# First full version of the hand-synchronised hybrid block kernel: split-precision attention A, ternary FFN, rotary attention B, second FFN, looped over the batch

A Trainium2 kernel in raw Bass, reviewed for correctness before it was run.

## The reference

~~~python
import numpy as np
import jax
import jax.numpy as jnp
def _softmax(x, axis=-1):
    return jax.nn.softmax(x, axis=axis)
def _gelu(x):
    return jax.nn.gelu(x, approximate=True)
def _silu(x):
    return jax.nn.silu(x)
def _sigmoid(x):
    return jax.nn.sigmoid(x)
def _layernorm(x, axis=-1, eps=1e-05):
    m = jnp.mean(x, axis=axis, keepdims=True)
    v = jnp.var(x, axis=axis, keepdims=True)
    return (x - m) / jnp.sqrt(v + eps)
def _scatter_add(tgt, idx, src, axis=0):
    return tgt.at[idx].add(src)
def _segment_sum(src, seg, n):
    return jax.ops.segment_sum(src, seg, n)
kernel_name = 'mk_hybrid_d1_jaxref_r4_74d2f4'
def setup_inputs(seed: int=0):
    np.random.seed(seed)
    _w = jnp.asarray
    def _L0_attn_a_setup():
        import jax, jax.numpy as jnp
        import numpy as np
        import math
        INPUT_WIDTH = 256
        KEY_WIDTH = 64
        VALUE_WIDTH = 64
        NUM_HEADS = 16
        key = jax.random.key(seed)
        k_x, k_q, k_k, k_v, k_p = jax.random.split(key, 5)
        n, s = (2, 512)
        scale = 1.0 / math.sqrt(INPUT_WIDTH)
        X = jax.random.normal(k_x, (n, s, INPUT_WIDTH), dtype=jnp.float32)
        Wq = jax.random.uniform(k_q, (INPUT_WIDTH, NUM_HEADS * KEY_WIDTH), jnp.float32, -scale, scale)
        Wk = jax.random.uniform(k_k, (INPUT_WIDTH, NUM_HEADS * KEY_WIDTH), jnp.float32, -scale, scale)
        Wv = jax.random.uniform(k_v, (INPUT_WIDTH, NUM_HEADS * VALUE_WIDTH), jnp.float32, -scale, scale)
        p_scale = 1.0 / math.sqrt(NUM_HEADS * VALUE_WIDTH)
        Wpost = jax.random.uniform(k_p, (NUM_HEADS * VALUE_WIDTH, INPUT_WIDTH), jnp.float32, -p_scale, p_scale)
        return {'X': X, 'Wq': Wq, 'Wk': Wk, 'Wv': Wv, 'Wpost': Wpost}
    _L0_attn_a_in = _L0_attn_a_setup()
    def _L0_attn_b_setup():
        import jax, jax.numpy as jnp
        import numpy as np
        NUM_HEADS = 16
        EMBED_DIM = 256
        HEAD_DIM = EMBED_DIM // NUM_HEADS
        ROPE_BASE = 10000.0
        def _split_heads(x):
            B, T, _ = x.shape
            return x.reshape(B, T, NUM_HEADS, HEAD_DIM).transpose(0, 2, 1, 3)
        def _rope(q, k):
            T = q.shape[-2]
            half = HEAD_DIM // 2
            dtype = q.dtype
            pos = jnp.arange(T, dtype=dtype)[:, None]
            idx = jnp.arange(half, dtype=dtype)[None, :]
            inv_freq = 1.0 / ROPE_BASE ** (idx / jnp.asarray(half, dtype))
            angles = pos * inv_freq
            sin = jnp.sin(angles)[None, None]
            cos = jnp.cos(angles)[None, None]
            def rot(x):
                x1, x2 = jnp.split(x, 2, axis=-1)
                return jnp.concatenate([x1 * cos - x2 * sin, x1 * sin + x2 * cos], axis=-1)
            return (rot(q), rot(k))
        key = jax.random.key(seed)
        ks = jax.random.split(key, 5)
        B, T, D = (2, 512, EMBED_DIM)
        s = 1.0 / np.sqrt(D)
        return {'x': jax.random.normal(ks[0], (B, T, D), jnp.float32), 'wq_w': jax.random.normal(ks[1], (D, D), jnp.float32) * s, 'wq_b': jnp.zeros((D,), jnp.float32), 'wk_w': jax.random.normal(ks[2], (D, D), jnp.float32) * s, 'wk_b': jnp.zeros((D,), jnp.float32), 'wv_w': jax.random.normal(ks[3], (D, D), jnp.float32) * s, 'wv_b': jnp.zeros((D,), jnp.float32), 'wo_w': jax.random.normal(ks[4], (D, D), jnp.float32) * s, 'wo_b': jnp.zeros((D,), jnp.float32)}
    _L0_attn_b_in = _L0_attn_b_setup()
    def _L0_ffn_setup():
        import jax, jax.numpy as jnp
        import numpy as np
        EPS = 1e-05
        def _quantize(W):
            gamma = jnp.mean(jnp.abs(W))
            return jnp.clip(jnp.round(W / (gamma + EPS)), -1.0, 1.0)
        key = jax.random.key(seed)
        k_x, k_w1, k_b1, k_w2, k_b2 = jax.random.split(key, 5)
        n_embd = 256
        d_ff = 4 * n_embd
        B, S = (4, 1024)
        bound1 = 1.0 / np.sqrt(n_embd)
        bound2 = 1.0 / np.sqrt(d_ff)
        x = jax.random.normal(k_x, (B, S, n_embd), dtype=jnp.float32)
        W1 = jax.random.uniform(k_w1, (d_ff, n_embd), jnp.float32, -bound1, bound1)
        b1 = jax.random.uniform(k_b1, (d_ff,), jnp.float32, -bound1, bound1)
        W2 = jax.random.uniform(k_w2, (n_embd, d_ff), jnp.float32, -bound2, bound2)
        b2 = jax.random.uniform(k_b2, (n_embd,), jnp.float32, -bound2, bound2)
        return {'x': x, 'W1': W1, 'b1': b1, 'W2': W2, 'b2': b2}
    _L0_ffn_in = _L0_ffn_setup()
    _d = {'L0_attn_a_X': _L0_attn_a_in['X'], 'L0_attn_a_Wq': _L0_attn_a_in['Wq'], 'L0_attn_a_Wk': _L0_attn_a_in['Wk'], 'L0_attn_a_Wv': _L0_attn_a_in['Wv'], 'L0_attn_a_Wpost': _L0_attn_a_in['Wpost'], 'L0_attn_b_wq_w': _L0_attn_b_in['wq_w'], 'L0_attn_b_wq_b': _L0_attn_b_in['wq_b'], 'L0_attn_b_wk_w': _L0_attn_b_in['wk_w'], 'L0_attn_b_wk_b': _L0_attn_b_in['wk_b'], 'L0_attn_b_wv_w': _L0_attn_b_in['wv_w'], 'L0_attn_b_wv_b': _L0_attn_b_in['wv_b'], 'L0_attn_b_wo_w': _L0_attn_b_in['wo_w'], 'L0_attn_b_wo_b': _L0_attn_b_in['wo_b'], 'L0_ffn_W1': _L0_ffn_in['W1'], 'L0_ffn_b1': _L0_ffn_in['b1'], 'L0_ffn_W2': _L0_ffn_in['W2'], 'L0_ffn_b2': _L0_ffn_in['b2']}
    _x0 = _d['L0_attn_a_X']
    _d['L0_attn_a_X'] = jax.random.normal(jax.random.fold_in(jax.random.key(seed), 1), (16, 512, 256), dtype=_x0.dtype)
    del _x0
    return _d
def reference(L0_attn_a_X, L0_attn_a_Wq, L0_attn_a_Wk, L0_attn_a_Wv, L0_attn_a_Wpost, L0_attn_b_wq_w, L0_attn_b_wq_b, L0_attn_b_wk_w, L0_attn_b_wk_b, L0_attn_b_wv_w, L0_attn_b_wv_b, L0_attn_b_wo_w, L0_attn_b_wo_b, L0_ffn_W1, L0_ffn_b1, L0_ffn_W2, L0_ffn_b2):
    def _L0_attn_a_ref(X, Wq, Wk, Wv, Wpost):
        import jax, jax.numpy as jnp
        import numpy as np
        import math
        INPUT_WIDTH = 256
        KEY_WIDTH = 64
        VALUE_WIDTH = 64
        NUM_HEADS = 16
        n, s, _ = X.shape
        Q = (X @ Wq).reshape(n, s, NUM_HEADS, KEY_WIDTH)
        K = (X @ Wk).reshape(n, s, NUM_HEADS, KEY_WIDTH)
        V = (X @ Wv).reshape(n, s, NUM_HEADS, VALUE_WIDTH)
        inv_sqrt_d = 1.0 / math.sqrt(KEY_WIDTH)
        raw_attn = jnp.einsum('bshe,bthe->bsth', Q, K * inv_sqrt_d)
        attn = jax.nn.softmax(raw_attn, axis=2)
        A = jnp.einsum('bsth,bthe->bshe', attn, V).reshape(n, s, NUM_HEADS * VALUE_WIDTH)
        A = jax.nn.gelu(A, approximate=False)
        P = A @ Wpost
        return X + P
    def _L0_attn_b_ref(x, wq_w, wq_b, wk_w, wk_b, wv_w, wv_b, wo_w, wo_b):
        import jax, jax.numpy as jnp
        import numpy as np
        NUM_HEADS = 16
        EMBED_DIM = 256
        HEAD_DIM = EMBED_DIM // NUM_HEADS
        ROPE_BASE = 10000.0
        def _split_heads(x):
            B, T, _ = x.shape
            return x.reshape(B, T, NUM_HEADS, HEAD_DIM).transpose(0, 2, 1, 3)
        def _rope(q, k):
            T = q.shape[-2]
            half = HEAD_DIM // 2
            dtype = q.dtype
            pos = jnp.arange(T, dtype=dtype)[:, None]
            idx = jnp.arange(half, dtype=dtype)[None, :]
            inv_freq = 1.0 / ROPE_BASE ** (idx / jnp.asarray(half, dtype))
            angles = pos * inv_freq
            sin = jnp.sin(angles)[None, None]
            cos = jnp.cos(angles)[None, None]
            def rot(x):
                x1, x2 = jnp.split(x, 2, axis=-1)
                return jnp.concatenate([x1 * cos - x2 * sin, x1 * sin + x2 * cos], axis=-1)
            return (rot(q), rot(k))
        B, T, D = x.shape
        q = _split_heads(x @ wq_w + wq_b)
        k = _split_heads(x @ wk_w + wk_b)
        v = _split_heads(x @ wv_w + wv_b)
        q, k = _rope(q, k)
        scale = HEAD_DIM ** (-0.5)
        logits = jnp.einsum('bhqd,bhkd->bhqk', q, k) * scale
        attn = jax.nn.softmax(logits, axis=-1)
        y = jnp.einsum('bhqk,bhkd->bhqd', attn, v)
        y = y.transpose(0, 2, 1, 3).reshape(B, T, D)
        return y @ wo_w + wo_b
    def _L0_ffn_ref(x, W1, b1, W2, b2):
        import jax, jax.numpy as jnp
        import numpy as np
        EPS = 1e-05
        def _quantize(W):
            gamma = jnp.mean(jnp.abs(W))
            return jnp.clip(jnp.round(W / (gamma + EPS)), -1.0, 1.0)
        Wq1 = _quantize(W1)
        Wq2 = _quantize(W2)
        h = jax.nn.relu(jnp.einsum('bsd,fd->bsf', x, Wq1) + b1)
        out = jnp.einsum('bsf,df->bsd', h, Wq2) + b2
        return out
    x = L0_attn_a_X
    x = x + _L0_attn_a_ref(_layernorm(x, axis=-1), L0_attn_a_Wq, L0_attn_a_Wk, L0_attn_a_Wv, L0_attn_a_Wpost)
    x = x + _L0_ffn_ref(_layernorm(x, axis=-1), L0_ffn_W1, L0_ffn_b1, L0_ffn_W2, L0_ffn_b2)
    x = x + _L0_attn_b_ref(_layernorm(x, axis=-1), L0_attn_b_wq_w, L0_attn_b_wq_b, L0_attn_b_wk_w, L0_attn_b_wk_b, L0_attn_b_wv_w, L0_attn_b_wv_b, L0_attn_b_wo_w, L0_attn_b_wo_b)
    x = x + _L0_ffn_ref(_layernorm(x, axis=-1), L0_ffn_W1, L0_ffn_b1, L0_ffn_W2, L0_ffn_b2)
    return x
_drawn_inputs = setup_inputs
def setup_inputs(seed=0):
    import zlib
    import numpy as np
    out = dict(_drawn_inputs(seed))
    spreads = {'L0_attn_b_wq_b': (0.0, 0.8),
     'L0_attn_b_wk_b': (0.0, 0.8),
     'L0_attn_b_wv_b': (0.0, 2.0),
     'L0_attn_b_wo_b': (0.0, 2.0)}
    factors = {'L0_attn_a_Wq': 8.0,
     'L0_attn_a_Wk': 8.0,
     'L0_attn_a_Wv': 8.0,
     'L0_attn_a_Wpost': 8.0,
     'L0_attn_b_wq_w': 8.0,
     'L0_attn_b_wk_w': 8.0,
     'L0_attn_b_wv_w': 8.0,
     'L0_attn_b_wo_w': 8.0,
     'L0_ffn_b1': 8.0,
     'L0_ffn_b2': 200.0}
    for name, (base, spread) in spreads.items():
        noise = np.random.default_rng([zlib.crc32(name.encode()), seed]).standard_normal(out[name].shape)
        drawn = base * np.exp(spread * noise) if base else spread * noise
        out[name] = jnp.asarray(drawn.astype(out[name].dtype))
    for name, factor in factors.items():
        out[name] = (out[name] * factor).astype(out[name].dtype)
    return out
~~~

## The kernel

A first version; none has passed the check yet.

The kernel keeps all weights resident in SBUF and runs the whole four-layer block for one batch element per trip of a device loop, with every cross-engine dependency within a trip carried by a named semaphore. Projections and scores use float32r matmuls on hi/lo split operands, so that the sharp softmaxes keep close to fp32 accuracy. FFN weights are quantised once to exact ternary values, and the activations are split the same way. Scores, maxima, exponentials, transposes and value products form a software pipeline over half-sequence units, and one 102 KiB arena is reused from phase to phase.

~~~python
import concourse.bass as bass
from concourse import mybir
from contextlib import ExitStack
def hybrid_block_kernel(nc, X, WQ, WK, WV, WPOST, WB, BQK, BV, WO, BO, W1T, B1, W2T, B2, COS, SIN, OUT):
    F32, F32R = mybir.dt.float32, mybir.dt.float32r
    ALU = mybir.AluOpType
    ACT = mybir.ActivationFunctionType
    AX = mybir.AxisListType
    P = 128
    BATCH, S, D = X.shape
    TB = S // P
    KT = D // P
    DA = WQ.shape[1]
    H = 16
    HA = DA // H
    HB = D // H
    PAIRS = H // 2
    FF = W1T.shape[1]
    FT = FF // P
    QUADS = H // 4
    EPS = 1e-5
    SCALE_A = float(HA) ** -0.5
    SCALE_B = float(HB) ** -0.5
    UNITS = 2 * H
    HS = S // 2
    ctx = ExitStack()
    with ctx:
        KB = 1024
        def sb(name, shape, dt=F32):
            return ctx.enter_context(nc.sbuf_tensor(name, shape, dt))
        wa_hi = sb("wa_hi", [P, KT, 3 * DA], F32R)
        wa_lo = sb("wa_lo", [P, KT, 3 * DA], F32R)
        wpost = sb("wpost", [P, DA // P, D])
        w1 = sb("w1", [P, KT, FF], F32R)
        w2 = sb("w2", [P, FT, D], F32R)
        wb_hi = sb("wb_hi", [P, KT, 3 * D], F32R)
        wb_lo = sb("wb_lo", [P, KT, 3 * D], F32R)
        wo = sb("wo", [P, QUADS, D])
        cos = sb("cos", [P, S])
        sin = sb("sin", [P, S])
        bqk = sb("bqk", [P, 4])
        bqk_raw = sb("bqk_raw", [P, 4])
        b1 = sb("b1", [P, FT])
        bv_rows = sb("bv_rows", [P, D])
        bo_rows = sb("bo_rows", [P, D])
        b2_rows = sb("b2_rows", [P, D])
        ident = sb("ident", [P, P])
        gamma = sb("gamma", [P, 2])
        half_gamma = sb("half_gamma", [P, 2, 2])
        abs_sum = sb("abs_sum", [P, 2])
        x = sb("x", [P, TB, D])
        stats = sb("stats", [P, TB, 6])
        mean_var = sb("mean_var", [P, TB, 2])
        rstd = sb("rstd", [P, TB])
        minus_half = sb("minus_half", [P, TB])
        neg_max = sb("neg_max", [P, 4, 2])
        sums = sb("sums", [P, 2, 4 * TB])
        recip = sb("recip", [P, 2, 4 * TB])
        arena = sb("arena", [P, 102 * KB // 4])
        ARENA = nc.lookup_mloc(arena).addr
        def at(name, kb, shape, dt=F32):
            return nc.alloc_sbuf_tensor_at(name, shape, dt, offset=ARENA + kb * KB)
        xh = at("xh", 0, [P, KT, S], F32R)
        xl = at("xl", 4, [P, KT, S], F32R)
        xn = at("xn", 8, [P, TB, D])
        v_a = at("v_a", 12, [P, TB, DA])
        heads_a = at("heads_a", 28, [P, PAIRS, S])
        stack_a = at("stack_a", 44, [P, 2, 2, 3, S], F32R)
        et_a = at("et_a", 68, [P, 4, TB, HS])
        e_a = at("e_a", 84, [P, 2, 2, S])
        raw_a = at("raw_a", 92, [P, 4, S], F32R)
        rs = at("rs", 100, [P, S])
        h32 = at("h32", 12, [P, 2, S])
        h_hi = at("h_hi", 68, [P, FT, S], F32R)
        h_lo = at("h_lo", 84, [P, FT, S], F32R)
        v_b = at("v_b", 12, [P, TB, H, 32])
        k_stack = at("k_stack", 20, [P, H, S], F32R)
        q_stack = at("q_stack", 52, [P, PAIRS, S], F32R)
        qk_flat = at("qk_flat", 68, [P, 4, S])
        rope_hl = at("rope_hl", 76, [P, 2, 2, 2, S], F32R)
        rot = at("rot", 92, [P, 4, S])
        et_b = at("et_b", 68, [P, 6, TB, HS])
        e_b = at("e_b", 92, [P, 2, 2, S])
        heads_b = at("heads_b", 0, [P, QUADS, S])
        wa_raw = at("wa_raw", 0, [P, KT, 3 * DA])
        w1_raw = at("w1_raw", 24, [P, KT, FF])
        w2_raw = at("w2_raw", 32, [P, FT, D])
        wb_raw = at("wb_raw", 40, [P, KT, 3 * D])
        below = at("below", 46, [P, KT * FF])
        ones = at("ones", 54, [P, P])
        def ps(name, shape):
            return ctx.enter_context(nc.psum_tensor(name, shape, F32))
        ps_s = ps("ps_s", [P, 4, S])
        ps_t = ps("ps_t", [P, 2, S])
        ps_o = ps("ps_o", [P, S])
        ps_m = ps("ps_m", [P, S])
        ids = []
        def sem(name):
            h = ctx.enter_context(nc.semaphore(name))
            ids.append(h.num)
            return h
        weights_in = sem("weights_in")
        consts_set = sem("consts_set")
        abs_summed = sem("abs_summed")
        gamma_summed = sem("gamma_summed")
        dve_step = sem("dve_step")
        x_in = sem("x_in")
        x_out = sem("x_out")
        var_ready = sem("var_ready")
        rstd_ready = sem("rstd_ready")
        xn_ready = sem("xn_ready")
        xt_ready = sem("xt_ready")
        xh_ready = sem("xh_ready")
        xl_ready = sem("xl_ready")
        va_proj = sem("va_proj")
        va_even = sem("va_even")
        va_odd = sem("va_odd")
        proj_ready = sem("proj_ready")
        hi_ready = sem("hi_ready")
        lo_ready = sem("lo_ready")
        stacked = [sem("stacked0"), sem("stacked1")]
        qk_done = sem("qk_done")
        max_done = sem("max_done")
        exp_done = sem("exp_done")
        tr_done = sem("tr_done")
        et_act = sem("et_act")
        et_dve = sem("et_dve")
        av_done = sem("av_done")
        recip_ready = sem("recip_ready")
        rows_ready = sem("rows_ready")
        rs_ready = sem("rs_ready")
        normed = sem("normed")
        gelu_done = sem("gelu_done")
        post_done = sem("post_done")
        h_proj = sem("h_proj")
        relu_done = sem("relu_done")
        h_split = sem("h_split")
        y_done = sem("y_done")
        cleared = sem("cleared")
        bqk_proj = sem("bqk_proj")
        bqk_flat_ready = sem("bqk_flat_ready")
        vb_proj = sem("vb_proj")
        vb_ready = sem("vb_ready")
        roped = sem("roped")
        b_stacked = sem("b_stacked")
        wo_done = sem("wo_done")
        result = sem("result")
        every_sem = range(min(ids), max(ids) + 1)
        with nc.Block() as block:
            @block.sync
            def _(sp):
                for i, w in enumerate((WQ, WK, WV)):
                    sp.dma_start(wa_raw[:, :, i * DA:(i + 1) * DA],
                                 w.rearrange("(k p) n -> p k n", p=P)).then_inc(weights_in, 16)
                sp.dma_start(w1_raw[:, :, :], W1T.rearrange("(k p) n -> p k n", p=P)).then_inc(weights_in, 16)
                sp.dma_start(w2_raw[:, :, :], W2T.rearrange("(k p) n -> p k n", p=P)).then_inc(weights_in, 16)
                sp.dma_start(wb_raw[:, :, :], WB.rearrange("(k p) n -> p k n", p=P)).then_inc(weights_in, 16)
                sp.dma_start(wpost[:, :, :], WPOST.rearrange("(k p) n -> p k n", p=P)).then_inc(weights_in, 16)
                sp.dma_start(cos[:, :], COS).then_inc(weights_in, 16)
                sp.dma_start(sin[:, :], SIN).then_inc(weights_in, 16)
                sp.dma_start(bqk_raw[:, :], BQK).then_inc(weights_in, 16)
                sp.dma_start(b1[:, :], B1).then_inc(weights_in, 16)
                for rows, src in ((bv_rows, BV), (bo_rows, BO), (b2_rows, B2)):
                    sp.dma_start(rows[:, :], src.to_broadcast([P, D])).then_inc(weights_in, 16)
                sp.wait_ge(consts_set, 1)
                for j in range(4):
                    sp.dma_start(wo[32 * j:32 * j + HB, :, :], WO[j]).then_inc(weights_in, 16)
                sp.wait_ge(weights_in, 18 * 16)
            @block.gpsimd
            def _(pool):
                nc.gpsimd.memset(wo[:, :, :], 0.0).then_inc(consts_set, 1)
                nc.gpsimd.memset(ones[:, :], 1.0).then_inc(consts_set, 1)
                nc.gpsimd.memset(ident[:, :], 0.0).then_inc(consts_set, 1)
                nc.gpsimd.memset(minus_half[:, :], -0.5).then_inc(consts_set, 1)
                pool.wait_ge(consts_set, 3)
                nc.gpsimd.affine_select(out=ident[:, :], in_=ident[:, :], compare_op=ALU.not_equal, fill=1.0,
                                        base=0, pattern=[[-1, P]], channel_multiplier=1).then_inc(consts_set, 1)
            @block.tensor
            def _(pe):
                pe.wait_ge(consts_set, 2)
                pe.wait_ge(abs_summed, 2)
                nc.tensor.matmul(ps_m[:, 0:2], ones[:, :], abs_sum[:, :], start=True, stop=True).then_inc(gamma_summed, 1)
            @block.vector
            def _(dve):
                steps = [0]
                def link(ins):
                    steps[0] += 1
                    ins.then_inc(dve_step, 1)
                    dve.wait_ge(dve_step, steps[0])
                dve.wait_ge(weights_in, 18 * 16)
                nc.vector.tensor_reduce(abs_sum[:, 0:1], w1_raw[:, :, :].rearrange("p k n -> p (k n)"), AX.X, ALU.add,
                                        apply_absolute_value=True).then_inc(abs_summed, 1)
                nc.vector.tensor_reduce(abs_sum[:, 1:2], w2_raw[:, :, :].rearrange("p k n -> p (k n)"), AX.X, ALU.add,
                                        apply_absolute_value=True).then_inc(abs_summed, 1)
                link(nc.vector.tensor_copy(wa_hi[:, :, :], wa_raw[:, :, :]))
                nc.vector.tensor_tensor(wa_lo[:, :, :], wa_raw[:, :, :], wa_hi[:, :, :], ALU.subtract)
                link(nc.vector.tensor_copy(wb_hi[:, :, :], wb_raw[:, :, :]))
                nc.vector.tensor_tensor(wb_lo[:, :, :], wb_raw[:, :, :], wb_hi[:, :, :], ALU.subtract)
                nc.vector.tensor_scalar(bqk[:, 0:2], bqk_raw[:, 0:2], SCALE_B, None, ALU.mult)
                nc.vector.tensor_copy(bqk[:, 2:4], bqk_raw[:, 2:4])
                dve.wait_ge(gamma_summed, 1)
                link(nc.vector.tensor_scalar(gamma[:, :], ps_m[:, 0:2], 1.0 / (D * FF), EPS, ALU.mult, ALU.add))
                link(nc.vector.tensor_scalar(half_gamma[:, 0, :], gamma[:, :], 0.5, None, ALU.mult))
                link(nc.vector.tensor_scalar(half_gamma[:, 1, :], gamma[:, :], -0.5, None, ALU.mult))
                for i, (raw, w) in enumerate(((w1_raw, w1), (w2_raw, w2))):
                    flat = raw[:, :, :].rearrange("p k n -> p (k n)")
                    link(nc.vector.tensor_scalar(below[:, :], flat, half_gamma[:, 1, i:i + 1], None, ALU.is_lt))
                    link(nc.vector.scalar_tensor_tensor(w[:, :, :].rearrange("p k n -> p (k n)"), flat,
                                                        half_gamma[:, 0, i:i + 1], below[:, :],
                                                        ALU.is_gt, ALU.subtract))
        nc.all_engine_barrier(sems_to_clear=every_sem)
        with nc.Fori(0, BATCH) as b:
            with nc.Block() as block:
                @block.sync
                def _(sp):
                    sp.dma_start(x[:, :, :], X[b, :, :].rearrange("(t p) d -> p t d", p=P)).then_inc(x_in, 16)
                    for p in range(PAIRS):
                        sp.wait_ge(lo_ready, 2 * p + 2)
                        if p >= 2:
                            sp.wait_ge(qk_done, 4 * (p - 1))
                        for h in range(2):
                            src = slice(HA * h, HA * (h + 1))
                            dst = stack_a[:, p % 2, h, :, :].bitcast(F32)
                            raw = raw_a[:, :, :].bitcast(F32)
                            sp.dma_start(dst[0:HA, 0, :], raw[src, 0, :]).then_inc(stacked[p % 2], 16)
                            sp.dma_start(dst[0:HA, 1:3, :], raw[src, 2:4, :]).then_inc(stacked[p % 2], 16)
                            sp.dma_start(dst[HA:P, :, :], raw[src, 1:4, :]).then_inc(stacked[p % 2], 16)
                    sp.wait_ge(cleared, 2)
                    sp.wait_ge(roped, 2)
                    for h in range(H):
                        lanes = slice(8 * h, 8 * h + 8)
                        r0 = 64 * (h % 2)
                        for part in range(2):
                            rows = slice(r0 + 32 * part, r0 + 32 * part + 32)
                            sp.dma_start(k_stack[rows, h, :].bitcast(F32), rope_hl[lanes, 1, :, :, :].bitcast(F32))\
                                .then_inc(b_stacked, 16)
                            for twice in range(2):
                                rows = slice(r0 + 32 * part + twice, r0 + 32 * part + twice + 31, 2)
                                sp.dma_start(q_stack[rows, h // 2, :].bitcast(F32), rope_hl[lanes, 0, :, part, :].bitcast(F32))\
                                    .then_inc(b_stacked, 16)
                    sp.wait_ge(result, TB)
                    sp.dma_start(OUT[b, :, :].rearrange("(t p) d -> p t d", p=P), x[:, :, :]).then_inc(x_out, 16)
                    sp.wait_ge(x_out, 16)
                @block.gpsimd
                def _(pool):
                    def inverse_deviation(n):
                        pool.wait_ge(var_ready, n + 1)
                        nc.gpsimd.tensor_tensor(rstd[:, :], rstd[:, :], minus_half[:, :], ALU.pow).then_inc(rstd_ready, 1)
                    inverse_deviation(0)
                    inverse_deviation(1)
                    pool.wait_ge(post_done, TB)
                    nc.gpsimd.memset(k_stack[:, :, :].bitcast(F32), 0.0).then_inc(cleared, 1)
                    nc.gpsimd.memset(q_stack[:, :, :].bitcast(F32), 0.0).then_inc(cleared, 1)
                    inverse_deviation(2)
                    pool.wait_ge(y_done, TB)
                    nc.gpsimd.memset(v_b[:, :, :, :], 0.0).then_inc(cleared, 1)
                    inverse_deviation(3)
                @block.tensor
                def _(pe):
                    mm, tr = nc.tensor.matmul, nc.tensor.transpose
                    def transpose_x(n):
                        for k in range(KT):
                            for t in range(TB):
                                if k == 0:
                                    pe.wait_ge(xn_ready, TB * n + t + 1)
                                last = tr(ps_t[:, k, t * P:(t + 1) * P], xn[:, t, k * P:(k + 1) * P], ident[:, :])
                            last.then_inc(xt_ready, 1)
                        pe.wait_ge(xl_ready, KT * (n + 1))
                    def passes(hi, lo):
                        for k in range(KT):
                            yield k, xh, hi
                            yield k, xh, lo
                        for k in range(KT):
                            yield k, xl, hi
                    def feature_major(out, hi, lo, c0):
                        todo = list(passes(hi, lo))
                        for i, (k, xs, w) in enumerate(todo):
                            last = mm(out, w[:, k, c0:c0 + P], xs[:, k, :], start=(i == 0), stop=(i == len(todo) - 1))
                        return last
                    def token_major(out, hi, lo, t, c0, n):
                        todo = list(passes(hi, lo))
                        for i, (k, xs, w) in enumerate(todo):
                            last = mm(out, xs[:, k, t * P:(t + 1) * P], w[:, k, c0:c0 + n],
                                      start=(i == 0), stop=(i == len(todo) - 1))
                        return last
                    def transposes(u, e):
                        pe.wait_ge(exp_done, u + 1)
                        for t in range(TB):
                            for j in range(2):
                                c = (t % 2) * HS + j * P
                                last = tr(ps_t[:, t // 2, c:c + P], e[:, u % 2, j, t * P:(t + 1) * P], ident[:, :])
                        last.then_inc(tr_done, 1)
                    transpose_x(0)
                    for g in range(2 * TB):
                        if g >= 4:
                            pe.wait_ge((va_even, va_odd)[g % 2], (g - 4) // 2 + 1)
                        token_major(ps_s[:, g % 4, :], wa_hi, wa_lo, g // 2, 2 * DA + (g % 2) * S, S).then_inc(va_proj, 1)
                    def project(p, i):
                        if p or i:
                            pe.wait_ge(lo_ready, 2 * p + i)
                        if p >= 3:
                            pe.wait_ge(rs_ready, p - 2)
                        feature_major(ps_m[:, :], wa_hi, wa_lo, i * DA + p * P).then_inc(proj_ready, 1)
                    def scores_a(u):
                        p, half, h = u // 4, (u // 2) % 2, u % 2
                        if u % 4 == 0:
                            pe.wait_ge(stacked[p % 2], 6 * 16 * (p // 2 + 1))
                        if u >= 2:
                            pe.wait_ge(exp_done, u - 1)
                        st = stack_a[:, p % 2, h, :, :]
                        for j in range(2):
                            c = (2 * half + j) * P
                            out = ps_s[:, 2 * (u % 2) + j, :]
                            mm(out, st[:, 0, c:c + P], st[:, 1, :], start=True, stop=False)
                            last = mm(out, st[:, 0, c:c + P], st[:, 2, :], start=False, stop=True)
                        last.then_inc(qk_done, 1)
                    def values_a(n):
                        p, half = n // 2, n % 2
                        pe.wait_ge(et_act, 2 * n + 2)
                        pe.wait_ge(et_dve, 2 * n + 2)
                        if half == 0 and p >= 1:
                            pe.wait_ge(normed, p)
                        for t in range(TB):
                            for h in range(2):
                                c = (2 * p + h) * HA
                                last = mm(ps_o[HA * h:HA * (h + 1), half * HS:(half + 1) * HS], v_a[:, t, c:c + HA],
                                          et_a[:, (2 * n + h) % 4, t, :], start=(t == 0), stop=(t == TB - 1))
                        last.then_inc(av_done, 1)
                    def reciprocal_rows(n, group, width):
                        pe.wait_ge(recip_ready, n + 1)
                        if n:
                            pe.wait_ge(rs_ready, n)
                        for t in range(TB):
                            for h in range(group):
                                r = recip[:, n % 2, h * TB + t:h * TB + t + 1].to_broadcast([P, width])
                                last = mm(ps_m[width * h:width * (h + 1), t * P:(t + 1) * P], r, ident[:, :],
                                          start=True, stop=True)
                        last.then_inc(rows_ready, 1)
                    for p in range(2):
                        project(p, 0)
                        project(p, 1)
                    pe.wait_ge(va_even, TB)
                    pe.wait_ge(va_odd, TB)
                    scores_a(0)
                    scores_a(1)
                    for u in range(UNITS):
                        p, r = u // 4, u % 4
                        if u + 2 < UNITS:
                            scores_a(u + 2)
                        if r == 0 and p:
                            values_a(2 * p - 1)
                            pe.wait_ge(lo_ready, 2 * min(p + 1, PAIRS - 1) + 2)
                            reciprocal_rows(p - 1, 2, HA)
                        if r == 2:
                            values_a(2 * p)
                        if u >= 1:
                            pe.wait_ge(et_act, u)
                            pe.wait_ge(et_dve, u)
                        transposes(u, e_a)
                        if r >= 2 and p + 2 < PAIRS:
                            project(p + 2, r - 2)
                    values_a(2 * PAIRS - 1)
                    reciprocal_rows(PAIRS - 1, 2, HA)
                    for k in range(DA // P):
                        if k % 2 == 0:
                            pe.wait_ge(gelu_done, k // 2 + 1)
                        for t in range(TB):
                            last = mm(ps_s[:, t, 0:D], heads_a[:, k, t * P:(t + 1) * P], wpost[:, k, :],
                                      start=(k == 0), stop=(k == DA // P - 1))
                            if k == DA // P - 1:
                                last.then_inc(post_done, 1)
                    y_banks = [ps_t[:, 0, :], ps_t[:, 1, :], ps_o[:, :], ps_m[:, :]]
                    def ffn(n):
                        transpose_x(1 + 2 * n)
                        def up(f):
                            if f >= 4:
                                pe.wait_ge(relu_done, FT * n + f - 3)
                            todo = [(k, xs) for xs in (xh, xl) for k in range(KT)]
                            for i, (k, xs) in enumerate(todo):
                                last = mm(ps_s[:, f % 4, :], w1[:, k, f * P:(f + 1) * P], xs[:, k, :],
                                          start=(i == 0), stop=(i == len(todo) - 1))
                            last.then_inc(h_proj, 1)
                        for f in range(3):
                            up(f)
                        for f in range(FT):
                            if f + 3 < FT:
                                up(f + 3)
                            pe.wait_ge(h_split, FT * n + f + 1)
                            for t in range(TB):
                                for i, part in enumerate((h_hi, h_lo)):
                                    last = mm(y_banks[t][:, 0:D], part[:, f, t * P:(t + 1) * P], w2[:, f, :],
                                              start=(f == 0 and i == 0), stop=(f == FT - 1 and i == 1))
                                if f == FT - 1:
                                    last.then_inc(y_done, 1)
                    ffn(0)
                    transpose_x(2)
                    for j in range(4):
                        feature_major(ps_s[:, j, :], wb_hi, wb_lo, j * P).then_inc(bqk_proj, 1)
                    for t in range(TB):
                        token_major(y_banks[t][:, 0:D], wb_hi, wb_lo, t, 2 * D, D).then_inc(vb_proj, 1)
                    def scores_b(u):
                        half, h = (u // 4) % 2, 4 * (u // 8) + u % 4
                        if u >= 2:
                            pe.wait_ge(exp_done, UNITS + u - 1)
                        for j in range(2):
                            c = (2 * half + j) * P
                            last = mm(ps_s[:, 2 * (u % 2) + j, :], q_stack[:, h // 2, c:c + P], k_stack[:, h, :],
                                      start=True, stop=True)
                        last.then_inc(qk_done, 1)
                    def values_b(n):
                        quad, half = n // 2, n % 2
                        pe.wait_ge(et_act, UNITS + 4 * n + 4)
                        pe.wait_ge(et_dve, UNITS + 4 * n + 4)
                        if half == 0 and quad >= 1:
                            pe.wait_ge(normed, PAIRS + quad)
                        for t in range(TB):
                            for h in range(4):
                                last = mm(ps_o[32 * h:32 * (h + 1), half * HS:(half + 1) * HS], v_b[:, t, 4 * quad + h, :],
                                          et_b[:, (4 * n + h) % 6, t, :], start=(t == 0), stop=(t == TB - 1))
                        last.then_inc(av_done, 1)
                    pe.wait_ge(b_stacked, 6 * H * 16)
                    pe.wait_ge(vb_ready, TB)
                    scores_b(0)
                    scores_b(1)
                    for u in range(UNITS):
                        if u + 2 < UNITS:
                            scores_b(u + 2)
                        if u % 4 == 0 and u:
                            values_b(u // 4 - 1)
                        if u % 8 == 0 and u:
                            reciprocal_rows(PAIRS + u // 8 - 1, 4, 32)
                        if u >= 1:
                            pe.wait_ge(et_act, UNITS + u)
                            pe.wait_ge(et_dve, UNITS + u)
                        transposes(UNITS + u, e_b)
                    values_b(2 * QUADS - 1)
                    reciprocal_rows(PAIRS + QUADS - 1, 4, 32)
                    for g in range(QUADS):
                        pe.wait_ge(normed, PAIRS + g + 1)
                        for t in range(TB):
                            last = mm(ps_s[:, t, 0:D], heads_b[:, g, t * P:(t + 1) * P], wo[:, g, :],
                                      start=(g == 0), stop=(g == QUADS - 1))
                            if g == QUADS - 1:
                                last.then_inc(wo_done, 1)
                    ffn(1)
                @block.scalar
                def _(act):
                    def x_high(n):
                        for k in range(KT):
                            act.wait_ge(xt_ready, KT * n + k + 1)
                            nc.scalar.activation(xh[:, k, :], ps_t[:, k, :], ACT.Copy).then_inc(xh_ready, 1)
                    def exps(u, e, n, i):
                        act.wait_ge(max_done, u + 1)
                        if u >= 2:
                            act.wait_ge(tr_done, u - 1)
                        for j in range(2):
                            ins = nc.scalar.activation(e[:, u % 2, j, :], ps_s[:, 2 * (u % 2) + j, :], ACT.Exp,
                                                       bias=neg_max[:, u % 4, j:j + 1],
                                                       accum_out=sums[:, n % 2, i + j:i + j + 1])
                        ins.then_inc(exp_done, 1)
                    def evacuate(u, et):
                        act.wait_ge(tr_done, u + 1)
                        nc.scalar.activation(et[:, 2:4, :].rearrange("p t s -> p (t s)"), ps_t[:, 1, :], ACT.Copy)\
                            .then_inc(et_act, 1)
                    def rows(n):
                        act.wait_ge(rows_ready, n + 1)
                        if n >= 1:
                            act.wait_ge(normed, n)
                        nc.scalar.activation(rs[:, :], ps_m[:, :], ACT.Copy).then_inc(rs_ready, 1)
                    x_high(0)
                    for g in range(0, 2 * TB, 2):
                        act.wait_ge(va_proj, g + 1)
                        nc.scalar.activation(v_a[:, g // 2, 0:S], ps_s[:, g % 4, :], ACT.Copy).then_inc(va_even, 1)
                    def high(p, i):
                        act.wait_ge(proj_ready, 2 * p + i + 1)
                        if i == 0 and p >= 1:
                            act.wait_ge(stacked[(p - 1) % 2], 6 * 16 * ((p - 1) // 2 + 1))
                        nc.scalar.activation(raw_a[:, 2 * i, :], ps_m[:, :], ACT.Copy,
                                             scale=SCALE_A if i == 0 else 1.0).then_inc(hi_ready, 1)
                    def exps_a(u):
                        exps(u, e_a, u // 4, (u % 2) * TB + (u // 2) % 2 * 2)
                    for p in range(2):
                        high(p, 0)
                        high(p, 1)
                    exps_a(0)
                    for u in range(UNITS):
                        p, r = u // 4, u % 4
                        if u + 1 < UNITS:
                            exps_a(u + 1)
                        if r == 0 and p:
                            rows(p - 1)
                        if u >= 4:
                            act.wait_ge(av_done, (u - 4) // 2 + 1)
                        evacuate(u, et_a[:, u % 4, :, :])
                        if r >= 2 and p + 2 < PAIRS:
                            high(p + 2, r - 2)
                    rows(PAIRS - 1)
                    for c in range(DA // P // 2):
                        act.wait_ge(normed, 2 * c + 2)
                        tile = heads_a[:, 2 * c:2 * c + 2, :].rearrange("p k s -> p (k s)")
                        nc.scalar.activation(tile, tile, ACT.Gelu).then_inc(gelu_done, 1)
                    def ffn(n):
                        x_high(1 + 2 * n)
                        for f in range(FT):
                            act.wait_ge(h_proj, FT * n + f + 1)
                            if n or f >= 2:
                                act.wait_ge(h_split, FT * n + f - 1)
                            nc.scalar.activation(h32[:, f % 2, :], ps_s[:, f % 4, :], ACT.Relu,
                                                 bias=b1[:, f:f + 1]).then_inc(relu_done, 1)
                    ffn(0)
                    x_high(2)
                    for j in range(4):
                        act.wait_ge(bqk_proj, j + 1)
                        nc.scalar.activation(qk_flat[:, j, :], ps_s[:, j, :], ACT.Identity, bias=bqk[:, j:j + 1],
                                             scale=SCALE_B if j < 2 else 1.0).then_inc(bqk_flat_ready, 1)
                    def exps_b(u):
                        exps(UNITS + u, e_b, PAIRS + u // 8, (u % 4) * TB + (u // 4) % 2 * 2)
                    exps_b(0)
                    for u in range(UNITS):
                        if u + 1 < UNITS:
                            exps_b(u + 1)
                        if u % 8 == 0 and u:
                            rows(PAIRS + u // 8 - 1)
                        if u >= 6:
                            act.wait_ge(av_done, 2 * PAIRS + (u - 6) // 4 + 1)
                        evacuate(UNITS + u, et_b[:, u % 6, :, :])
                    rows(PAIRS + QUADS - 1)
                    ffn(1)
                @block.vector
                def _(dve):
                    steps = [0]
                    def link(ins):
                        steps[0] += 1
                        ins.then_inc(dve_step, 1)
                        dve.wait_ge(dve_step, steps[0])
                    def layernorm(n):
                        for t in range(TB):
                            ins = nc.vector.bn_stats(stats[:, t, :], x[:, t, :])
                        link(ins)
                        for t in range(TB):
                            ins = nc.vector.bn_aggr(mean_var[:, t, :], stats[:, t, :])
                        link(ins)
                        nc.vector.tensor_scalar(rstd[:, :], mean_var[:, :, 1], EPS, None, ALU.add).then_inc(var_ready, 1)
                        dve.wait_ge(rstd_ready, n + 1)
                        for t in range(TB):
                            nc.vector.tensor_scalar(xn[:, t, :], x[:, t, :], mean_var[:, t, 0:1], rstd[:, t:t + 1],
                                                    ALU.subtract, ALU.mult).then_inc(xn_ready, 1)
                        dve.wait_ge(xn_ready, TB * (n + 1))
                    def x_low(n):
                        for k in range(KT):
                            dve.wait_ge(xh_ready, KT * n + k + 1)
                            nc.vector.tensor_tensor(xl[:, k, :], ps_t[:, k, :], xh[:, k, :], ALU.subtract)\
                                .then_inc(xl_ready, 1)
                    def unit_max(u):
                        dve.wait_ge(qk_done, u + 1)
                        nc.vector.reduce_max(neg_max[:, u % 4, :], ps_s[:, 2 * (u % 2):2 * (u % 2) + 2, :], AX.X, negate=True)\
                            .then_inc(max_done, 1)
                    def invert(n, group):
                        nc.vector.reciprocal(recip[:, n % 2, 0:group * TB], sums[:, n % 2, 0:group * TB]).then_inc(recip_ready, 1)
                    dve.wait_ge(x_in, 16)
                    layernorm(0)
                    link(nc.vector.tensor_tensor(x[:, :, :], x[:, :, :], xn[:, :, :], ALU.add))
                    x_low(0)
                    for g in range(1, 2 * TB, 2):
                        dve.wait_ge(va_proj, g + 1)
                        nc.vector.tensor_copy(v_a[:, g // 2, S:DA], ps_s[:, g % 4, :]).then_inc(va_odd, 1)
                    def low(p, i):
                        dve.wait_ge(hi_ready, 2 * p + i + 1)
                        nc.vector.scalar_tensor_tensor(raw_a[:, 2 * i + 1, :], ps_m[:, :], SCALE_A if i == 0 else 1.0,
                                                       raw_a[:, 2 * i, :], ALU.mult, ALU.subtract).then_inc(lo_ready, 1)
                    def norm_a(p):
                        dve.wait_ge(rs_ready, p + 1)
                        dve.wait_ge(av_done, 2 * p + 2)
                        nc.vector.tensor_tensor(heads_a[:, p, :], ps_o[:, :], rs[:, :], ALU.mult).then_inc(normed, 1)
                    for p in range(2):
                        low(p, 0)
                        low(p, 1)
                    unit_max(0)
                    unit_max(1)
                    for u in range(UNITS):
                        p, r = u // 4, u % 4
                        if r == 0 and p:
                            dve.wait_ge(exp_done, 4 * p)
                            invert(p - 1, 2)
                        if u + 2 < UNITS:
                            unit_max(u + 2)
                        if u >= 4:
                            dve.wait_ge(av_done, (u - 4) // 2 + 1)
                        dve.wait_ge(tr_done, u + 1)
                        nc.vector.tensor_copy(et_a[:, u % 4, 0:2, :].rearrange("p t s -> p (t s)"), ps_t[:, 0, :])\
                            .then_inc(et_dve, 1)
                        if r == 0 and p:
                            norm_a(p - 1)
                        if r >= 2 and p + 2 < PAIRS:
                            low(p + 2, r - 2)
                    dve.wait_ge(exp_done, UNITS)
                    invert(PAIRS - 1, 2)
                    norm_a(PAIRS - 1)
                    for t in range(TB):
                        dve.wait_ge(post_done, t + 1)
                        ins = nc.vector.tensor_tensor(x[:, t, :], x[:, t, :], ps_s[:, t, 0:D], ALU.add)
                    link(ins)
                    y_banks = [ps_t[:, 0, :], ps_t[:, 1, :], ps_o[:, :], ps_m[:, :]]
                    def ffn(n):
                        layernorm(1 + 2 * n)
                        link(nc.vector.tensor_tensor(x[:, :, :], x[:, :, :], rows_of(b2_rows), ALU.add))
                        x_low(1 + 2 * n)
                        for f in range(FT):
                            dve.wait_ge(relu_done, FT * n + f + 1)
                            link(nc.vector.tensor_copy(h_hi[:, f, :], h32[:, f % 2, :]))
                            nc.vector.tensor_tensor(h_lo[:, f, :], h32[:, f % 2, :], h_hi[:, f, :], ALU.subtract)\
                                .then_inc(h_split, 1)
                        for t in range(TB):
                            dve.wait_ge(y_done, TB * n + t + 1)
                            ins = nc.vector.tensor_tensor(x[:, t, :], x[:, t, :], y_banks[t][:, 0:D], ALU.add)
                            if n:
                                ins.then_inc(result, 1)
                        if not n:
                            link(ins)
                    def rows_of(tile):
                        return tile[:, :].rearrange("p (o d) -> p o d", o=1).to_broadcast([P, TB, D])
                    ffn(0)
                    layernorm(2)
                    link(nc.vector.tensor_tensor(x[:, :, :], x[:, :, :], rows_of(bo_rows), ALU.add))
                    x_low(2)
                    for i in range(2):
                        dve.wait_ge(bqk_flat_ready, 2 * i + 2)
                        a, c = qk_flat[:, 2 * i, :], qk_flat[:, 2 * i + 1, :]
                        nc.vector.tensor_tensor(rot[:, 0, :], a, cos[:, :], ALU.mult)
                        nc.vector.tensor_tensor(rot[:, 1, :], c, sin[:, :], ALU.mult)
                        nc.vector.tensor_tensor(rot[:, 2, :], a, sin[:, :], ALU.mult)
                        link(nc.vector.tensor_tensor(rot[:, 3, :], c, cos[:, :], ALU.mult))
                        nc.vector.tensor_tensor(rot[:, 0, :], rot[:, 0, :], rot[:, 1, :], ALU.subtract)
                        link(nc.vector.tensor_tensor(rot[:, 2, :], rot[:, 2, :], rot[:, 3, :], ALU.add))
                        link(nc.vector.tensor_copy(rope_hl[:, i, :, 0, :], rot[:, 0:3:2, :]))
                        nc.vector.tensor_tensor(rope_hl[:, i, :, 1, :], rot[:, 0:3:2, :], rope_hl[:, i, :, 0, :],
                                                ALU.subtract).then_inc(roped, 1)
                        dve.wait_ge(roped, i + 1)
                    dve.wait_ge(cleared, 3)
                    for t in range(TB):
                        dve.wait_ge(vb_proj, t + 1)
                        nc.vector.tensor_tensor(v_b[:, t, :, 0:HB],
                                                y_banks[t][:, 0:D].rearrange("p (h d) -> p h d", d=HB),
                                                bv_rows[:, :].rearrange("p (h d) -> p h d", d=HB), ALU.add)\
                            .then_inc(vb_ready, 1)
                    def norm_b(g):
                        dve.wait_ge(rs_ready, PAIRS + g + 1)
                        dve.wait_ge(av_done, 2 * PAIRS + 2 * g + 2)
                        nc.vector.tensor_tensor(heads_b[:, g, :], ps_o[:, :], rs[:, :], ALU.mult).then_inc(normed, 1)
                    unit_max(UNITS)
                    unit_max(UNITS + 1)
                    for u in range(UNITS):
                        if u % 8 == 0 and u:
                            dve.wait_ge(exp_done, UNITS + u)
                            invert(PAIRS + u // 8 - 1, 4)
                        if u + 2 < UNITS:
                            unit_max(UNITS + u + 2)
                        if u >= 6:
                            dve.wait_ge(av_done, 2 * PAIRS + (u - 6) // 4 + 1)
                        dve.wait_ge(tr_done, UNITS + u + 1)
                        nc.vector.tensor_copy(et_b[:, u % 6, 0:2, :].rearrange("p t s -> p (t s)"), ps_t[:, 0, :])\
                            .then_inc(et_dve, 1)
                        if u % 8 == 0 and u:
                            norm_b(u // 8 - 1)
                    dve.wait_ge(exp_done, 2 * UNITS)
                    invert(PAIRS + QUADS - 1, 4)
                    norm_b(QUADS - 1)
                    for t in range(TB):
                        dve.wait_ge(wo_done, t + 1)
                        ins = nc.vector.tensor_tensor(x[:, t, :], x[:, t, :], ps_s[:, t, 0:D], ALU.add)
                    link(ins)
                    ffn(1)
            nc.all_engine_barrier(sems_to_clear=every_sem)
def kernel(**inputs):
    import numpy as np
    import concourse.bacc as bacc
    from concourse.bass_utils import run_bass_kernel_spmd
    def get(name):
        return np.asarray(inputs["L0_" + name])
    half, tokens = 8, 512
    pos = np.arange(tokens, dtype=np.float32)[:, None]
    freq = np.float32(1.0) / np.float32(10000.0) ** (np.arange(half, dtype=np.float32) / np.float32(half))
    angles = (pos * freq[None, :]).astype(np.float32)
    cos = np.ascontiguousarray(np.tile(np.cos(angles).astype(np.float32).T, (16, 1)))
    sin = np.ascontiguousarray(np.tile(np.sin(angles).astype(np.float32).T, (16, 1)))
    def halves(w):
        lead = w.shape[:-1]
        return np.swapaxes(w.reshape(*lead, 16, 2, 8), -3, -2).reshape(*lead, 256)
    wb = np.concatenate([halves(get("attn_b_wq_w")), halves(get("attn_b_wk_w")), get("attn_b_wv_w")], axis=1)
    bqk = np.concatenate([halves(get("attn_b_wq_b")), halves(get("attn_b_wk_b"))]).reshape(4, 128).T
    wo = get("attn_b_wo_w").reshape(4, 4, 16, 256).transpose(1, 2, 0, 3)
    arrays = {
        "X": get("attn_a_X"), "WQ": get("attn_a_Wq"), "WK": get("attn_a_Wk"), "WV": get("attn_a_Wv"),
        "WPOST": get("attn_a_Wpost"), "WB": wb, "BQK": bqk, "BV": get("attn_b_wv_b").reshape(1, 256), "WO": wo,
        "BO": get("attn_b_wo_b").reshape(1, 256), "W1T": get("ffn_W1").T, "B1": get("ffn_b1").reshape(8, 128).T,
        "W2T": get("ffn_W2").T, "B2": get("ffn_b2").reshape(1, 256), "COS": cos, "SIN": sin,
    }
    arrays = {name: np.ascontiguousarray(a) for name, a in arrays.items()}
    nc = bacc.Bacc("TRN2", target_bir_lowering=False, num_devices=1)
    args = [nc.dram_tensor(name, a.shape, mybir.dt.from_np(a.dtype), kind="ExternalInput").ap()
            for name, a in arrays.items()]
    out = nc.dram_tensor("OUT", arrays["X"].shape, mybir.dt.float32, kind="ExternalOutput").ap()
    hybrid_block_kernel(nc, *args, out)
    r = run_bass_kernel_spmd(nc, [arrays], core_ids=[0])
    return r.results[0]["OUT"]
~~~

## The check

The check is the build for the chip, then a run in the instruction-level simulator with its race detector on. The run must end, and the outputs must be finite and agree with the reference within bounds. The ways it can end:

A. it passes
B. a data race: two accesses to the same memory (SBUF, PSUM or DRAM) that nothing orders, a PSUM bank conflict among them
C. a semaphore race: a wait that different increments can meet, or an increment or clear that is not ordered with a wait and can change what the wait sees
D. deadlock or hang: instructions wait on each other for ever, whether the build finds the cycle, the simulator stops, or the run times out
E. NaN or inf turns up in an output or on the way
F. wrong values: finite, but they differ from the reference by more than the check allows
G. a read of memory that was never written or still holds another tile's data, or an access out of bounds
H. the build refuses the kernel: no space, an operand or instruction that the hardware rules do not allow, or a check of the builder such as low-precision accumulation
I. the chip stops the program with an error

## The review, before the run

**Space.** The named tensors take about 100 KiB and the arena 102 KiB, near 202 KiB per partition. The Trainium skill's SBUF page gives about 208 KiB usable. PSUM is 4+2+1+1 = 8 banks. About 47 semaphores are used.

**Setup.** There are 18 weight DMAs against `18 * 16`. The `wo` DMAs follow the memset through `consts_set`, which only Pool raises. The ternary rule `(w > g/2) - (w < -g/2)` equals round-and-clip, and every step through `below` is linked.

**Stacking, attention A.**
- `raw_a` is rewritten by `high(p, 0)` only after `stacked[(p - 1) % 2]` reaches `6 * 16 * ((p - 1) // 2 + 1)`, when all six reads of pair p-1 have landed.
- `stack_a[p % 2]` is refilled after `qk_done >= 4 * (p - 1)`, the last score of pair p-2.
- Pair p+2 cannot raise the semaphore early: its DMAs follow scores that already waited for pair p.

**PSUM, attention A.**
- `ps_s`: `scores_a(u)` waits for `exp_done >= u - 1`, and each exp follows the max of its unit.
- `ps_t`: `transposes(u)` follows `et_act` and `et_dve >= u`. ACT and DVE read different banks.
- `ps_m`: the projection waits for `lo_ready` and, from p = 3, `rs_ready >= p - 2`. `reciprocal_rows(p - 1)` waits for the lows of pair p+1.
- `ps_o`: `values_a(2p)` waits for `normed >= p`. The second half's start flag clears written-bits, not the first half's finished data. Heads occupy different quadrants.

**Pipeline at u = 4.** `scores_a(6)` needs exp 4, issued in ACT's trip 3. `values_a(1)` needs four evacuations. `reciprocal_rows(0)` needs `invert(0)`, which DVE issues before its trip-4 copy. ACT reaches `rows(0)` before `evacuate(4)`, and DVE reaches `norm_a(0)` after its copy. No cycle.

**Small buffers.** `neg_max` has four slots, and `scores(u+4)` already implies exp u+2. `sums` and `recip` alternate, and `invert(p-2)` precedes the maxima that release pair p. `et_a` slot u%4 waits for `av_done >= (u - 4) // 2 + 1`. In B, six slots wait for `(u - 6) // 4 + 1` plus 16.

**Arena reuse.**
- `k_stack` and `q_stack` are cleared after `post_done >= 4`, behind the last reads of `v_a`, `heads_a` and `stack_a`.
- `v_b` is cleared after `y_done >= 4`, behind `h32`.
- `et_b` covers `rope_hl`, but its first write follows PE's wait for `6 * H * 16` = 1536 = 96 DMAs × 16.
- `heads_b` covers `xh`/`xl` after PE finished with them. `ffn(1)` rewrites them behind `xt_ready`.

**Layouts.** Rotary row `4*lane + 2*half + hl` of k meets the same q row, with q hi in the first 32 rows and lo in the next. All four products are summed. The other head's rows of `k_stack` are zero. `WO` as [j, d, quad] matches partition 32j+d, with the gaps zeroed in both `wo` and `v_b`. The stop `twice + 31` gives 16 rows and stays within 128.

**FFN.** Bank f%4 waits for `relu_done` f-3, and `h32` waits for `h_split` f-1. `h_hi` is linked before `h_lo` reads it. Each y tile has its own bank.

**Loop end.** SP waits for `x_out`, and every DMA semaphore has been waited to its full total before the clearing barrier. `dve_step` restarts with it.

**Numerics.** Logits in B have a spread near 64, so plain float32r would fail. The three-pass projections and four-product scores leave roughly 1e-5 relative error. This relies on float32r writes rounding, so that the lo part is the true remainder. Exponents are at most 0.

**Least trust.** The stacking DMAs of attention B come first. `k_stack[rows, h, :]` is [32, 512] against a [8, 2, 2, 512] source, and the q destinations step two partitions. The element order is right, so it works if the builder accepts unequal shapes. The two unordered interleaved q writes are disjoint row by row, but a detector that used bounding boxes would see an overlap. Next are the 32-wide outputs at partition 96 in `values_b` and `reciprocal_rows`. The Trainium skill's TensorE page allows a tile position of 96. Last is `ALU.pow` in a Pool `tensor_tensor`. None of these is shown to be illegal.

Chances: A 50%, B 10%, C 2%, D 4%, E 1%, F 11%, G 3%, H 18%, I 1%.

Forecast: A

## The result

The version passed the check.

## Why

The run passed. No run above leaves any part out, so what follows is read from the code, and every slip named below is not run.

**Score banks.** Two units share the four banks of `ps_s`. `scores_a(u)` waits for `exp_done` to reach `u - 1`, so unit u-2's exponentials have read the bank. Each exp waits for `max_done`, so DVE's read is covered too. A wait for `u - 2` would let a matmul write a bank that ACT may still be reading. PE's preceding transposes do not close that gap.

**Staging, attention A.** The six DMAs of a pair read `raw_a`, and the next pair rewrites it. `act.wait_ge(stacked[(p - 1) % 2], 6 * 16 * ((p - 1) // 2 + 1))` holds the write until all six have landed. DVE's low half follows through `hi_ready`. Without that line, pair 1's high part could overwrite `raw_a` while pair 0 is still being copied out.

**Stacks, attention B.** Each head issues two k and four q DMAs, so 16 heads give 96 DMAs and a count of 1536. `pe.wait_ge(b_stacked, 6 * H * 16)` waits for exactly that. A smaller count would not show which rows had landed.

The k clear is needed because the score product contracts all 128 rows and the other head's 64 rows of `k_stack` must be zero; it must come before the DMAs because it writes the whole of `k_stack`, the rows they fill included. `sp.wait_ge(cleared, 2)` orders this. The clear itself waits for `post_done` to reach `TB`, behind the last use of `stack_a` and `heads_a`. `v_b` lies over `h32`, so its clear waits for `y_done`.

**Accumulation groups.** `values_a` and `values_b` keep several groups open in one bank, since t is the outer loop and the head the inner one. The outputs start at `HA * h` and `32 * h`, so no two open groups share a 32-partition quadrant. Had two heads shared a quadrant in different columns, the second head's start flag would have cleared the first's written-bits. On a chip, the first head's second matmul would then have overwritten its sum: finite but wrong values.

**FFN buffers.** `h32` has two slots. The wait `h_split >= FT * n + f - 1` means tile f-2 has been split before its slot is rewritten. The copy into `h_hi` is passed through `link` before the subtraction reads it. The Trainium skill's VectorE page says a same-engine read after write is not safe by program order alone.

**Phase changes.** PE's next transposes wait for `xn_ready`. That follows DVE's adds from the output banks, which are passed through `link`. The value projection of attention B reuses the y banks after `xl_ready`, when both readers of `ps_t` are done. Scores in B start after `vb_ready` and `b_stacked`, which cover the readers of the y banks and `ps_s`.

**Numbers.** In the Q, K and V projections of both attentions the weights and normalised inputs have hi and lo parts, and three passes keep all but the lo-by-lo term. Attention B's stacked rows give all four products of q and k. With logits spread near 64, plain float32r scores would be at risk; that variant was not run.

**Not settled.** The pass does not show the error margin. It does not show which waits are indispensable: several are also implied by in-order engines, for example the `et_a` slot wait, since the transposes come after the value product on PE. It shows that the builder accepts the unequal DMA shapes, the outputs at partition 96 and the Pool power, but not by what rule.

## On a chip

The hi/lo scheme rests on float32r writes rounding on the chip, and nothing shown settles that. The ScalarE page reports measured `exp` error up to 165 ULP. No chip run or timing is shown.

## The review in hindsight

The forecast was right. What supported it was working the counts out with numbers: 96 DMAs against `6 * H * 16`, `exp_done >= u - 1` for the score banks, and the trip at u = 4, where ACT reaches `rows(0)` before `evacuate(4)` and DVE reaches `norm_a(0)` after its copy. The row match in attention B, `4*lane + 2*half + hl`, closed the most intricate layout.

Three points it listed under least trust bear on H, at 18%: the DMA shapes, the 32-wide outputs at partition 96, for which it cited an allowed tile position of 96, and `ALU.pow` on Pool. It said none was shown to be illegal and kept A ahead, and the pass bears that out.

One real gap is the phase changes in PSUM. The review treats `ps_t`, `ps_o` and `ps_m` within attention A and says "Each y tile has its own bank." It does not trace how the y banks pass to the next transposes, to the value projection and to attention B. `xn_ready`, `xl_ready` and `vb_ready` answer that, and they could have been quoted.

## What to carry to other kernels

When one arena or one set of PSUM banks serves several phases, trace each hand-over to the last reader of the old data and the wait that holds the first writer of the new. For a semaphore shared by several DMAs in flight together, count the DMAs and wait for their full total, since intermediate values do not say which bytes have landed. When accumulation groups that each begin with a start flag are open together in one PSUM bank, check that they lie in different 32-partition quadrants.
